# A change to a kernel

A Trainium2 kernel in Tile. Each change is traced through the code before it is run; then its result is given, and at the end why.

## The kernel

This version passes the check below.

~~~python
import math
from contextlib import ExitStack
import concourse.bass as bass
import concourse.tile as tile
from concourse import mybir
from concourse.masks import make_causal_mask, make_identity
from concourse._compat import with_exitstack
F32 = mybir.dt.float32
BF16 = mybir.dt.bfloat16
F32R = mybir.dt.float32r
I32 = mybir.dt.int32
AF = mybir.ActivationFunctionType
ALU = mybir.AluOpType
AX = mybir.AxisListType
PSUM = bass.MemoryType.PSUM
P = 128
GT = 4
EPS_LN = 1e-5
@with_exitstack
def two_layer_sandwich(
    ctx: ExitStack,
    tc: tile.TileContext,
    x,
    a0_wq,
    a0_bq,
    a0_wkv,
    a0_bkv,
    f0_w1,
    f0_w2,
    f0_w3,
    a1_wq,
    a1_wkv,
    a1_wc,
    f1_wg,
    f1_wu,
    f1_wd,
    rope_cos,
    rope_sin,
    ropeq_cos,
    ropeq_sin,
    out,
):
    nc = tc.nc
    B, T, D = x.shape
    NT = B * T // P
    NG = NT // GT
    TB = T // P
    DC = D // P
    GW = GT * P
    H0 = f0_w1.shape[1]
    HC = H0 // P
    FF = f1_wg.shape[1]
    NS = FF // (4 * P)
    xf = x.flatten_outer_dims().rearrange("(t p) d -> p t d", p=P)
    of = out.flatten_outer_dims().rearrange("(t p) d -> p t d", p=P)
    keep = ctx.enter_context(tc.tile_pool(name="keep", bufs=1))
    ps = ctx.enter_context(tc.tile_pool(name="ps", bufs=4, space=PSUM))
    n_o, n_ring = [0], [0]
    def ps_a(name):
        return ps.tile([P, 512], F32, tag="a", name=name)
    def ps_v(name):
        return ps.tile([P, 512], F32, tag="v", name=name, bufs=1)
    def ps_o(name):
        n_o[0] += 1
        if n_o[0] % 4 == 0:
            return ps_v(name)
        return ps.tile([P, 512], F32, tag="o", name=name, bufs=3)
    def ring(name, dtype=F32, shape=(P, 512)):
        n_ring[0] += 1
        if (n_ring[0] - 1) % 7 % 2:
            return ps.tile(list(shape), dtype, tag="o", name=name, bufs=3)
        return ps.tile(list(shape), dtype, tag="a", name=name)
    bank = [ps_a]
    ident = keep.tile([P, P], F32, tag="ident", name="ident")
    make_identity(nc, ident)
    ones = keep.tile([P, P], F32, tag="ones", name="ones")
    nc.gpsimd.memset(ones, 1.0)
    eps_t = keep.tile([P, 1], F32, tag="eps", name="eps_t")
    nc.gpsimd.memset(eps_t, EPS_LN)
    warm = keep.tile([P, 1], F32, tag="warm", name="warm")
    nc.scalar.activation(warm, eps_t, AF.Sqrt)
    x_sb = keep.tile([P, NT, D], F32, tag="x", name="x_sb")
    aw_stack, l0_stack, p0_stack = ExitStack(), ExitStack(), ExitStack()
    p0 = p0_stack.enter_context(tc.tile_pool(name="p0", bufs=1, side="right"))
    w0 = l0_stack.enter_context(tc.tile_pool(name="w0", bufs=1))
    s0 = l0_stack.enter_context(tc.tile_pool(name="s0", bufs=2))
    wq0 = p0.tile([P, DC, D], F32, tag="wq0", name="wq0")
    nc.scalar.dma_start(out=wq0, in_=a0_wq.rearrange("(c p) f -> p c f", p=P))
    wkv0 = p0.tile([P, DC, P], F32, tag="wkv0", name="wkv0")
    nc.scalar.dma_start(out=wkv0, in_=a0_wkv.rearrange("(c p) f -> p c f", p=P))
    w1 = w0.tile([P, DC, H0], F32R, tag="w1", name="w1")
    w2 = w0.tile([P, DC, H0], F32R, tag="w2", name="w2")
    w3 = w0.tile([P, HC, D], F32R, tag="w3", name="w3")
    def big(name, dtype):
        return s0.tile([P, DC * H0], dtype, tag="raw", name=name)
    def load_x(t0, t1):
        for t in range(t0, t1):
            nc.sync.dma_start(out=x_sb[:, t, :], in_=xf[:, t, :])
    def load_w(src, name):
        raw = big(f"raw_{name}", F32)
        s = src.rearrange("(c p) f -> p c f", p=P)
        n, f = s.shape[1:]
        for c in range(0, n, max(1, n // DC)):
            e = min(n, c + max(1, n // DC))
            nc.sync.dma_start(
                out=raw[:, c * f : e * f].rearrange("p (c f) -> p c f", f=f), in_=s[:, c:e, :]
            )
        return raw
    load_x(0, GT)
    bias = p0.tile([64, D + P], F32R, tag="bias", name="bias")
    ones_r = p0.tile([64, P], F32R, tag="ones_r", name="ones_r")
    braw = s0.tile([P, 2 * GW], F32, tag="hl", name="braw", bufs=4)[:64, : D + P]
    bhi = s0.tile([P, 2 * GW], F32R, tag="hl", name="bhi", bufs=4)[:64, : D + P]
    nc.gpsimd.memset(braw, 0.0)
    for row in (0, 32):
        nc.sync.dma_start(out=braw[row : row + 1, :D], in_=a0_bq.unsqueeze(0))
        nc.sync.dma_start(out=braw[row : row + 1, D:], in_=a0_bkv.unsqueeze(0))
    nc.gpsimd.tensor_copy(ones_r, ones[:64, :])
    nc.gpsimd.tensor_copy(bhi, braw)
    nc.gpsimd.tensor_tensor(bias, braw, bhi.bitcast(F32), ALU.subtract)
    nc.gpsimd.tensor_copy(bias[0:1, :], braw[0:1, :])
    raw1 = load_w(f0_w1, "w1")
    load_x(GT, 2 * GT)
    raw2 = load_w(f0_w2, "w2")
    load_x(2 * GT, NT)
    def ln_stats(pool, srcs, name, roots=True):
        n = len(srcs)
        st = pool.tile([P, n, 6], F32, tag=f"st{n}", name=f"st_{name}")
        mv = pool.tile([P, n, 2], F32, tag=f"mv{n}", name=f"mv_{name}", bufs=4)
        rs = pool.tile([P, n], F32, tag=f"rs{n}", name=f"rs_{name}", bufs=4)
        for k, s in enumerate(srcs):
            nc.vector.bn_stats(out=st[:, k, :], in_=s)
            nc.vector.bn_aggr(out=mv[:, k, :], in_=st[:, k, :])
        if roots:
            nc.scalar.activation(rs, mv[:, :, 1], AF.Sqrt, bias=eps_t)
            nc.vector.reciprocal(rs, rs)
            return mv, rs
        v = pool.tile([P, 2, n], F32, tag=f"nv{n}", name=f"nv_{name}", bufs=1)
        y = pool.tile([P, n], I32, tag=f"ny{n}", name=f"ny_{name}", bufs=1)
        nc.vector.tensor_scalar(v[:, 0, :], mv[:, :, 1], EPS_LN, None, ALU.add)
        nc.vector.tensor_scalar(y, v[:, 0, :].bitcast(I32), 1, None, ALU.logical_shift_right)
        nc.vector.tensor_scalar(rs.bitcast(I32), y, -1.0, 1597463007.0, ALU.mult, ALU.add)
        nc.vector.tensor_scalar(v[:, 0, :], v[:, 0, :], -0.5, None, ALU.mult)
        for _ in range(3):
            nc.vector.tensor_tensor(v[:, 1, :], rs, rs, ALU.mult)
            nc.vector.tensor_tensor(v[:, 1, :], v[:, 1, :], v[:, 0, :], ALU.mult)
            nc.vector.scalar_tensor_tensor(rs, v[:, 1, :], 1.5, rs, ALU.add, ALU.mult)
        return mv, rs
    def ln_apply(dst, src, mv, rs, k):
        nc.vector.tensor_scalar(
            dst, src, mv[:, k, 0:1], rs[:, k : k + 1], ALU.subtract, ALU.mult
        )
    def minus_mean(pool, mv, rs, n):
        nb = pool.tile([P, n], F32, tag=f"nb{n}", name=f"nb{n}")
        nc.vector.scalar_tensor_tensor(nb, mv[:, :, 0], -1.0, rs, ALU.mult, ALU.mult)
        return nb
    def transpose4(src, pt):
        for c in range(4):
            nc.tensor.transpose(pt[:, c * P : (c + 1) * P], src[:, c * P : (c + 1) * P], ident)
    def ln_residual(pool, src, t, name):
        mv, rs = ln_stats(pool, [src], name)
        tmp = pool.tile([P, D], F32, tag="tmp", name=f"tmp_{name}")
        ln_apply(tmp, src, mv, rs, 0)
        nc.gpsimd.tensor_tensor(x_sb[:, t, :], x_sb[:, t, :], tmp, ALU.add)
    NGRP, HPG, HD = 4, 8, 16
    NA = NGRP * HPG
    full = [P, NGRP, HPG, HD]
    ln0, scs, kvs = {}, {}, {}
    def l0_stats(g, ks=range(GT)):
        srcs = [x_sb[:, GT * g + k, :] for k in ks]
        mv, rs = ln_stats(s0, srcs, f"a0_{g}_{ks[0]}")
        for n, k in enumerate(ks):
            ln0[GT * g + k] = (mv, rs, n)
    xTs = {}
    def l0_pre(t):
        xn = s0.tile([P, D], F32, tag="xn", name=f"xna_{t}")
        ln_apply(xn, x_sb[:, t, :], *ln0.pop(t))
        pt = ps_o(f"pt_a0_{t}")
        transpose4(xn, pt)
        xTs[t] = p0.tile([P, DC, P], F32, tag="xT", name=f"xT_{t}", bufs=2)
        nc.scalar.copy(xTs[t].rearrange("p c t -> p (c t)"), pt)
    def l0_post(t):
        xT = xTs.pop(t)
        pq, pkv = ps_a(f"pq0_{t}"), ps_a(f"pkv0_{t}")
        for pa, c0, n, w in ((pq, 0, D, wq0), (pkv, D, P, wkv0)):
            for c in range(DC):
                nc.tensor.matmul(pa[:, :n], xT[:, c, :], w[:, c, :], start=(c == 0), stop=False)
            nc.tensor.matmul(pa[:, :n], ones_r, bias[:, c0 : c0 + n], start=False, stop=True)
        kv = p0.tile([P, NGRP, 2, HD], F32, tag="kv", name=f"kv_{t}", bufs=NT - GT)
        nc.scalar.copy(kv.rearrange("p g s d -> p (g s d)"), pkv[:, :P])
        qk = p0.tile([P, NGRP, HPG, HD], F32, tag="qk", name=f"qk_{t}", bufs=2)
        nc.vector.tensor_tensor(
            qk, pq.rearrange("p (g h d) -> p g h d", g=NGRP, h=HPG),
            kv[:, :, 0, :].unsqueeze(2).to_broadcast(full), ALU.mult,
        )
        g, k = divmod(t, GT)
        if k == 0:
            scs[g] = p0.tile([P, GT * NA, 1], F32, tag="sc", name=f"sc_{g}", bufs=NG)
        nc.vector.tensor_reduce(
            scs[g][:, k * NA : (k + 1) * NA, 0], qk.rearrange("p g h d -> p (g h) d"),
            AX.X, ALU.add,
        )
        kvs[t] = kv
    def l0_softmax(g):
        sc = scs.pop(g)
        mx = p0.tile([P, GT * NA], F32, tag="mx", name=f"mx_{g}", bufs=1)
        nc.vector.tensor_reduce(mx, sc, AX.X, ALU.max)
        at = p0.tile([P, GT * NA, 1], F32, tag="at", name=f"at_{g}", bufs=1)
        nc.vector.tensor_tensor(at, sc, mx.unsqueeze(2), ALU.subtract)
        nc.scalar.activation(at, at, AF.Exp, scale=1.0 / math.sqrt(HD))
        sm = p0.tile([P, GT * NA], F32, tag="mx", name=f"sm_{g}", bufs=1)
        nc.vector.tensor_reduce(sm, at, AX.X, ALU.add)
        nc.vector.reciprocal(sm, sm)
        nc.vector.tensor_tensor(at, at, sm.unsqueeze(2), ALU.mult)
        return at
    def l0_values(g, at):
        x = Half()
        x.ao = []
        for k in range(GT):
            ao = p0.tile([P, D], F32, tag="ao", name=f"ao_{g}_{k}", bufs=GT)
            nc.vector.tensor_tensor(
                ao.rearrange("p (g h d) -> p g h d", g=NGRP, h=HPG),
                at[:, k * NA : (k + 1) * NA, :]
                .rearrange("p (g h) o -> p g h o", g=NGRP).to_broadcast(full),
                kvs.pop(GT * g + k)[:, :, 1, :].unsqueeze(2).to_broadcast(full),
                ALU.mult,
            )
            x.ao.append(ao)
        x.mv, x.rs = ln_stats(s0, x.ao, f"ao_{g}")
        return x
    def l0_add(g, x):
        for k in range(GT):
            ln_apply(x.ao[k], x.ao[k], x.mv, x.rs, k)
            xt = x_sb[:, GT * g + k, :]
            nc.gpsimd.tensor_tensor(xt, xt, x.ao[k], ALU.add)
    class Half:
        pass
    NQC = H0
    def junk_tile(name):
        return s0.tile([P, 2, GW], F32, tag="hl", name=name, bufs=4).rearrange("p s t -> p (s t)").bitcast(BF16)
    def quant_sums(raw, name):
        part = s0.tile([P, DC], F32, tag="part", name=f"part_{name}")
        for c in range(DC):
            nc.scalar.activation(
                junk_tile(f"abs_{name}_{c}")[:, :NQC], raw[:, c * NQC : (c + 1) * NQC], AF.Abs,
                accum_out=part[:, c : c + 1],
            )
        return part
    def quant_limits(part, name, pt):
        nc.tensor.matmul(pt[:, :DC], ones, part, start=True, stop=True)
        tot = s0.tile([P, 1], F32, tag="tot", name=f"tot_{name}")
        nc.vector.tensor_reduce(tot, pt[:, :DC], AX.X, ALU.add)
        th = s0.tile([P, 2], F32, tag="th", name=f"th_{name}", bufs=3)
        half = 0.5 / (P * DC * NQC)
        nc.vector.tensor_scalar(th[:, 0:1], tot, half, 0.5e-8, ALU.mult, ALU.add)
        nc.vector.tensor_scalar(th[:, 1:2], th[:, 0:1], -1.0, None, ALU.mult)
        return th
    def quant_apply(wt, raw, th, c):
        w = raw[:, c * NQC : (c + 1) * NQC]
        neg = junk_tile(f"neg_{c}")[:, :NQC]
        nc.vector.tensor_scalar(neg, w, th[:, 1:2], None, ALU.is_lt)
        nc.vector.scalar_tensor_tensor(
            wt.rearrange("p c f -> p (c f)")[:, c * NQC : (c + 1) * NQC],
            w, th[:, 0:1], neg, ALU.is_gt, ALU.subtract,
        )
    def l0_xT_stats(g):
        x = Half()
        x.g = g
        x.mv, x.rs = ln_stats(s0, [x_sb[:, GT * g + k, :] for k in range(GT)], f"f0_{g}")
        x.T = big(f"xTg_{g}", F32R)[:, : 2 * DC * GW].rearrange("p (s c t) -> p s c t", s=2, c=DC)
        x.n = {}
        return x
    def l0_xT_norm(x, k):
        x.n[k] = s0.tile([P, D], F32, tag="xn", name=f"xnf_{x.g}_{k}")
        ln_apply(x.n[k], x_sb[:, GT * x.g + k, :], x.mv, x.rs, k)
    def l0_xT(x, ks, pts):
        for k, pt in zip(ks, pts):
            transpose4(x.n.pop(k), pt)
        for k, pt in zip(ks, pts):
            src = pt.rearrange("p (c t) -> p c t", c=DC)
            cols = slice(k * P, (k + 1) * P)
            nc.scalar.copy(x.T[:, 0, :, cols], src)
            nc.vector.tensor_tensor(
                x.T[:, 1, :, cols], src, x.T[:, 0, :, cols].bitcast(F32), ALU.subtract
            )
    def l0_hidden(g, hc, xT):
        cols = slice(hc * P, (hc + 1) * P)
        p1, p2 = ps_a(f"ph1_{g}_{hc}"), ps_a(f"ph2_{g}_{hc}")
        for pa, wt in ((p1, w1), (p2, w2)):
            for c in range(DC):
                for s in range(2):
                    nc.tensor.matmul(
                        pa, wt[:, c, cols], xT[:, s, c, :],
                        start=(c == 0 and s == 0), stop=(c == DC - 1 and s == 1),
                    )
        h = s0.tile([P, GW], F32, tag="h", name=f"h0_{g}_{hc}")
        nc.scalar.activation(h, p1, AF.Sigmoid)
        nc.vector.tensor_tensor(h, h, p2, ALU.mult)
        hl = s0.tile([P, 2, GW], F32R, tag="hl", name=f"hl0_{g}_{hc}", bufs=4)
        nc.scalar.copy(hl[:, 0, :], h)
        nc.gpsimd.tensor_tensor(hl[:, 1, :], h, hl[:, 0, :].bitcast(F32), ALU.subtract)
        return hl
    pos0 = {}
    def l0_out(g, hc, hl):
        if hc == 0:
            pos0[g] = [ps_o(f"po0_{g}_{k}") for k in range(GT)]
        for k in range(GT):
            for s in range(2):
                nc.tensor.matmul(
                    pos0[g][k], hl[:, s, k * P : (k + 1) * P], w3[:, hc, :],
                    start=(hc == 0 and s == 0), stop=(hc == HC - 1 and s == 1),
                )
        if hc == HC - 1:
            po = pos0.pop(g)
            mv, rs = ln_stats(s0, po, f"f0o_{g}")
            last = g == NG - 1
            if last:
                nb = minus_mean(s0, mv, rs, GT)
            for k in range(GT):
                tmp = s0.tile([P, D], F32, tag="xn", name=f"tmp_{g}_{k}")
                if last and k % 2:
                    nc.scalar.activation(
                        tmp, po[k], AF.Identity, scale=rs[:, k : k + 1], bias=nb[:, k : k + 1]
                    )
                else:
                    ln_apply(tmp, po[k], mv, rs, k)
                xt = x_sb[:, GT * g + k, :]
                eng = nc.vector if last and k % 2 else nc.gpsimd
                eng.tensor_tensor(xt, xt, tmp, ALU.add)
    NH, NKV, DK = 16, 4, 32
    REP = NH // NKV
    QK = D + NKV * DK
    NQ = T // GW
    dq = ctx.enter_context(
        tc.tile_pool(name="dq", bufs=B * NQ, space=bass.MemoryType.DRAM)
    )
    def transposed(src, pt, n=4):
        for c in range(n):
            nc.tensor.transpose(pt[:, c * P : (c + 1) * P], src[:, c * P : (c + 1) * P], ident)
    class Batch:
        pass
    class Task:
        pass
    def a1_start(b):
        st = Batch()
        st.b = b
        st.d, st.k, st.v = {}, {}, {}
        st.ln = {}
        st.oT = {}
        return st
    done = {}
    batches = {}
    def batch(b):
        if b not in batches:
            batches[b] = a1_start(b)
        return batches[b]
    def a1_stats(st, G):
        tiles = [x_sb[:, st.b * TB + G * GT + k, :] for k in range(GT)]
        mv, rs = ln_stats(aw, tiles, f"a1_{st.b}_{G}", roots=False)
        st.ln[G] = mv, rs, minus_mean(aw, mv, rs, GT)
    def project_parts(st, i, on_act=False):
        nm = f"{st.b}_{i}"
        h = Task()
        G, ig = divmod(i, GT)
        cols = slice(ig * P, (ig + 1) * P)
        def first():
            if ig == 0:
                st.d[G] = dq.tile([2, P, NKV + 1, GW], F32, tag="dq", name=f"dq_{nm}")
                if (st.b, G) == (0, 0):
                    st.v[G] = aw.tile([P, GT, NKV * DK], F32, tag="v0", name=f"v_{nm}")
                else:
                    st.v[G] = s1.tile([P, GT, NKV * DK], F32, tag="v", name=f"v_{nm}", bufs=3)
                if G not in st.ln:
                    a1_stats(st, G)
            mv, rs, nb = st.ln[G]
            xn = aw.tile([P, D], F32, tag="xn", name=f"xn1_{nm}")
            if on_act:
                nc.scalar.activation(
                    xn, x_sb[:, st.b * TB + i, :], AF.Identity, scale=rs[:, ig : ig + 1],
                    bias=nb[:, ig : ig + 1],
                )
            else:
                ln_apply(xn, x_sb[:, st.b * TB + i, :], mv, rs, ig)
            pt = bank[0](f"pxt_{nm}")
            transposed(xn, pt)
            h.xT = aw.tile([P, DC, P], F32, tag="xT", name=f"xT1_{nm}", bufs=2)
            nc.scalar.copy(h.xT.rearrange("p c t -> p (c t)"), pt)
        def second():
            pq = bank[0](f"pq1_{nm}")
            for c in range(DC):
                nc.tensor.matmul(
                    pq, h.xT[:, c, :], wq1[:, c, :], start=(c == 0), stop=(c == DC - 1)
                )
            pkv = bank[0](f"pkv1_{nm}")
            for c in range(DC):
                nc.tensor.matmul(
                    pkv[:, :256], h.xT[:, c, :], wkv1[:, c, :],
                    start=(c == 0), stop=(c == DC - 1),
                )
            nc.scalar.copy(st.v[G][:, ig, :], pkv[:, NKV * DK : 2 * NKV * DK])
            h.ra = aw.tile([P, NH + NKV, DK], F32, tag="ra", name=f"ra_{nm}", bufs=2)
            rb = aw.tile([P, NH + NKV, DK], F32, tag="rb", name=f"rb_{nm}")
            for h0, n, ps_qk, ct, sit in (
                (NH, NKV, pkv, cos_t, sin_t), (0, NH, pq, cosq_t, sinq_t)
            ):
                src = ps_qk[:, : n * DK].rearrange("p (h f) -> p h f", f=DK)
                ra_h, rb_h = h.ra[:, h0 : h0 + n, :], rb[:, h0 : h0 + n, :]
                nc.vector.tensor_tensor(
                    ra_h, src, ct[:, i, :].unsqueeze(1).to_broadcast([P, n, DK]), ALU.mult
                )
                half = [P, n, DK // 2]
                for par in range(2):
                    nc.vector.tensor_tensor(
                        rb_h[:, :, par::2], src[:, :, 1 - par :: 2],
                        sit[:, i, par::2].unsqueeze(1).to_broadcast(half), ALU.mult,
                    )
                nc.gpsimd.tensor_tensor(ra_h, ra_h, rb_h, ALU.add)
        def third():
            pq, pk = bank[0](f"pqT_{nm}"), bank[0](f"pkT_{nm}")
            ra = h.ra.rearrange("p h f -> p (h f)")
            transposed(ra[:, D:], pk, 1)
            transposed(ra, pq)
            hi, lo = [
                aw.tile([P, NKV + 1, P], F32R, tag=f"hl{n}", name=f"hl{n}_{nm}") for n in range(2)
            ]
            for pt, c0, c1 in ((pk, NKV, NKV + 1), (pq, 0, NKV)):
                src = pt[:, : (c1 - c0) * P].rearrange("p (c t) -> p c t", t=P)
                nc.scalar.copy(hi[:, c0:c1, :], src)
                nc.vector.tensor_tensor(
                    lo[:, c0:c1, :], src, hi[:, c0:c1, :].bitcast(F32), ALU.subtract
                )
            for n, half in enumerate((hi, lo)):
                nc.sync.dma_start(out=st.d[G][n, :, :, cols], in_=half.bitcast(F32))
        return [first, second, third]
    with tc.manual_schedule(engines={mybir.EngineType.PE}):
        l0_stats(0, range(1))
        l0_pre(0)
        l0_stats(0, range(1, GT))
        l0_pre(1)
        l0_post(0)
        part1 = quant_sums(raw1, "w1")
        th1 = quant_limits(part1, "w1", ps_o("psum_w1"))
        l0_pre(2)
        l0_post(1)
        l0_stats(1)
        l0_pre(3)
        quant_apply(w1, raw1, th1, 0)
        l0_post(2)
        l0_pre(4)
        quant_apply(w1, raw1, th1, 1)
        part2 = quant_sums(raw2, "w2")
        l0_post(3)
        l0_pre(5)
        quant_apply(w1, raw1, th1, 2)
        l0_post(4)
        th2 = quant_limits(part2, "w2", ps_o("psum_w2"))
        l0_stats(2)
        l0_pre(6)
        quant_apply(w1, raw1, th1, 3)
        raw3 = load_w(f0_w3, "w3")
        l0_post(5)
        l0_pre(7)
        at = l0_softmax(0)
        l0_post(6)
        l0_pre(8)
        ao = l0_values(0, at)
        l0_post(7)
        l0_pre(9)
        l0_add(0, ao)
        l0_post(8)
        l0_pre(10)
        l0_stats(3)
        l0_post(9)
        l0_pre(11)
        quant_apply(w2, raw2, th2, 0)
        l0_post(10)
        xs = l0_xT_stats(0)
        l0_pre(12)
        quant_apply(w2, raw2, th2, 1)
        l0_post(11)
        l0_pre(13)
        quant_apply(w2, raw2, th2, 2)
        l0_post(12)
        l0_pre(14)
        quant_apply(w2, raw2, th2, 3)
        part3 = quant_sums(raw3, "w3")
        l0_post(13)
        l0_pre(15)
        l0_xT_norm(xs, 0)
        l0_xT_norm(xs, 1)
        l0_post(14)
        l0_xT(xs, (0, 1), [ps_o(f"pt_f0_{k}") for k in (0, 1)])
        l0_xT_norm(xs, 2)
        l0_xT_norm(xs, 3)
        th3 = quant_limits(part3, "w3", ps_o("psum_w3"))
        l0_post(15)
        l0_xT(xs, (2, 3), [ps_o(f"pt_f0_{k}") for k in (2, 3)])
        pend = []
        def outs(n):
            for _ in range(n):
                l0_out(*pend.pop(0))
        for g in range(NG):
            nxt = None
            for hc in range(HC):
                pend.append((g, hc, l0_hidden(g, hc, xs.T)))
                if g == 0 and hc == 0:
                    for c in range(DC):
                        quant_apply(w3, raw3, th3, c)
                if hc == HC - 1:
                    outs(2)
                elif hc != 2 and (g > 0 or hc > 2):
                    outs(1)
                if g + 1 < NG:
                    if hc == 2:
                        at = l0_softmax(g + 1)
                        ao = l0_values(g + 1, at)
                    if hc == 3:
                        l0_add(g + 1, ao)
                    if hc == 4:
                        nxt = l0_xT_stats(g + 1)
                    if hc in (6, 7):
                        for k in (0, 1):
                            l0_xT_norm(nxt, 2 * (hc - 6) + k)
                    if hc in (7, 8):
                        ks = (2 * (hc - 7), 2 * (hc - 7) + 1)
                        l0_xT(nxt, ks, [ps_a(f"pt_f{g + 1}_{k}") for k in ks])
                else:
                    if hc == 0:
                        for G in range(NQ):
                            a1_stats(batch(0), G)
                        parts = [project_parts(batch(0), i) for i in range(GT)]
                    if 1 <= hc <= 2 * GT:
                        if hc % 2:
                            parts[hc // 2][0]()
                            if hc > 1:
                                parts[hc // 2 - 1][2]()
                        else:
                            parts[hc // 2 - 1][1]()
                    elif hc == 2 * GT + 1:
                        parts[GT - 1][2]()
                        done[0] = GT
                if g == NG - 2 and hc == 4:
                    p0_stack.close()
                    aw = aw_stack.enter_context(tc.tile_pool(name="aw", bufs=1, side="right"))
                    wq1 = aw.tile([P, DC, D], F32, tag="wq1", name="wq1")
                    wkv1 = aw.tile([P, DC, 256], F32, tag="wkv1", name="wkv1")
                    nc.sync.dma_start(out=wq1, in_=a1_wq.rearrange("(c p) f -> p c f", p=P))
                    nc.sync.dma_start(out=wkv1, in_=a1_wkv.rearrange("(c p) f -> p c f", p=P))
                    cos_t = aw.tile([P, TB, 32], F32, tag="cos", name="cos_t")
                    sin_t = aw.tile([P, TB, 32], F32, tag="sin", name="sin_t")
                    nc.sync.dma_start(out=cos_t, in_=rope_cos.rearrange("(t p) f -> p t f", p=P))
                    nc.sync.dma_start(out=sin_t, in_=rope_sin.rearrange("(t p) f -> p t f", p=P))
                    cosq_t = aw.tile([P, TB, 32], F32, tag="cosq", name="cosq_t")
                    sinq_t = aw.tile([P, TB, 32], F32, tag="sinq", name="sinq_t")
                    nc.sync.dma_start(out=cosq_t, in_=ropeq_cos.rearrange("(t p) f -> p t f", p=P))
                    nc.sync.dma_start(out=sinq_t, in_=ropeq_sin.rearrange("(t p) f -> p t f", p=P))
            xs = nxt
        outs(len(pend))
    l0_stack.close()
    at_stack = ExitStack()
    wc_pool = at_stack.enter_context(tc.tile_pool(name="wc", bufs=1))
    s1 = at_stack.enter_context(tc.tile_pool(name="s1", bufs=2))
    wc1 = wc_pool.tile([P, DC, D], F32, tag="wc1", name="wc1")
    nc.sync.dma_start(out=wc1, in_=a1_wc.rearrange("(c p) f -> p c f", p=P))
    identb = wc_pool.tile([P, P], BF16, tag="identb", name="identb")
    nc.vector.tensor_copy(identb, ident)
    cmaskb = wc_pool.tile([P, P], BF16, tag="cmaskb", name="cmaskb")
    cmask = s1.tile([P, D], F32, tag="xn", name="cmask", bufs=1)[:, :P]
    make_causal_mask(nc, cmask, mask_val=-3.0e38)
    nc.vector.tensor_copy(cmaskb, cmask)
    onesb = wc_pool.tile([P, P], BF16, tag="onesb", name="onesb")
    nc.gpsimd.memset(onesb, 1.0)
    pms = []
    for k in range(2):
        pm = wc_pool.tile([P, GT, REP, DK], BF16, tag=f"pm{k}", name=f"pm{k}")
        nc.gpsimd.memset(pm, 0.0)
        pms.append(pm)
    n_pm = 0
    def in_pieces(m, name):
        nonlocal n_pm
        pm = pms[n_pm % 2]
        n_pm += 1
        r1 = s1.tile([P, GT, REP], F32, tag="r1", name=f"r1_{name}")
        nc.vector.tensor_copy(pm[:, :, :, 0], m)
        nc.vector.tensor_tensor(r1, m, pm[:, :, :, 0], ALU.subtract)
        nc.vector.tensor_copy(pm[:, :, :, 1], r1)
        nc.vector.tensor_tensor(pm[:, :, :, 2], r1, pm[:, :, :, 1], ALU.subtract)
        return pm
    def pieces_T(pm, name):
        pt = ring(f"pmt_{name}", BF16, (P, GT, P))
        for ii in range(GT):
            nc.tensor.transpose(pt[:, ii, :], pm[:, ii, :, :].rearrange("p r f -> p (r f)"), identb)
        mT = s1.tile([P, GW], BF16, tag="mT", name=f"mT_{name}")
        nc.scalar.copy(mT, pt.rearrange("p i t -> p (i t)"))
        return mT
    def load_q(tk):
        tk.q = s1.tile([P, REP, GW], F32, tag="q4", name=f"q4_{tk.nm}", bufs=4)
        src = tk.st.d[tk.Q][:, :, tk.g, :].rearrange("s (r d) t -> s d r t", r=REP)
        for blk in range(4):
            nc.sync.dma_start(out=tk.q[blk * DK : (blk + 1) * DK], in_=src[blk % 2])
    def load_k(st, G):
        st.k[G] = s1.tile([P, NKV, GW], F32, tag="k4", name=f"k4_{st.b}_{G}", bufs=3)
        src = st.d[G][:, :, NKV, :].rearrange("s (g d) t -> s d g t", g=NKV)
        for blk in range(4):
            nc.sync.dma_start(out=st.k[G][blk * DK : (blk + 1) * DK], in_=src[blk // 2])
    def score_step(tk, ii, ch, heads):
        st, g, i = tk.st, tk.g, GT * tk.Q + ii
        k0 = ch * GW
        k1 = min(k0 + GW, (i + 1) * P)
        w = k1 - k0
        for r in heads:
            pa = ring(f"psc_{tk.nm}_{ii}_{ch}_{r}")
            nc.tensor.matmul(
                pa[:, :w], tk.q.bitcast(F32R)[:, r, ii * P : (ii + 1) * P],
                st.k[ch].bitcast(F32R)[:, g, :w],
                start=True, stop=True,
            )
            if k1 == (i + 1) * P:
                nc.tensor.matmul(
                    pa[:, w - P : w], identb, cmaskb, start=False, stop=True,
                    skip_group_check=True,
                )
            mx = tk.mx[:, ii, r, ch : ch + 1]
            nc.vector.tensor_reduce(mx, pa[:, :w], AX.X, ALU.max, negate=True)
            junk = s1.tile(
                [P, GW], BF16, tag="junk", name=f"junk_{tk.nm}_{ii}_{ch}_{r}", bufs=1
            )
            nc.scalar.activation(
                junk[:, :w], pa[:, :w], AF.Exp, bias=mx, accum_out=tk.sm[:, ii, r, ch : ch + 1]
            )
    LN2, R2 = math.log(2.0), math.sqrt(2.0)
    def minus_log(v, m, name):
        def tmp(tag, dtype=F32):
            return s1.tile([P, GT, REP], dtype, tag=tag, name=f"{tag}_{name}", bufs=1)
        vi = v.bitcast(I32)
        e, f = tmp("lge", I32), tmp("lgf", I32)
        ef, z, z2, p = tmp("lgw"), tmp("lgz"), tmp("lgy"), tmp("lgp")
        nc.vector.tensor_scalar(e, vi, 23, None, ALU.logical_shift_right)
        nc.vector.tensor_scalar(
            f, vi, 0x7FFFFF, 0x3F800000, ALU.bitwise_and, ALU.bitwise_or
        )
        fr = f.bitcast(F32)
        nc.vector.tensor_scalar(ef, e, -LN2, 126.5 * LN2, ALU.mult, ALU.add)
        nc.vector.tensor_scalar(z, fr, R2, None, ALU.add)
        nc.vector.reciprocal(z, z)
        nc.vector.scalar_tensor_tensor(z, fr, R2, z, ALU.subtract, ALU.mult)
        nc.vector.tensor_tensor(z2, z, z, ALU.mult)
        nc.vector.tensor_scalar(p, z2, 1.0 / 9.0, 1.0 / 7.0, ALU.mult, ALU.add)
        nc.vector.tensor_tensor(p, p, z2, ALU.mult)
        nc.vector.scalar_tensor_tensor(p, p, 1.0 / 5.0, z2, ALU.add, ALU.mult)
        nc.vector.scalar_tensor_tensor(p, p, 1.0 / 3.0, z2, ALU.add, ALU.mult)
        nc.vector.scalar_tensor_tensor(p, p, 1.0, z, ALU.add, ALU.mult)
        nc.vector.scalar_tensor_tensor(ef, p, -2.0, ef, ALU.mult, ALU.add)
        nc.vector.tensor_tensor(ef, ef, m, ALU.add)
        return ef
    def shifts(tk):
        m, sm = tk.mx[:, :, :, 0], tk.sm[:, :, :, 0]
        if tk.Q > 0:
            n = tk.Q + 1
            m = s1.tile([P, GT, REP], F32, tag="mfin", name=f"mfin_{tk.nm}")
            nc.vector.tensor_reduce(m, tk.mx[:, :, :, :n], AX.X, ALU.min)
            d = s1.tile([P, GT, REP, n], F32, tag="md", name=f"md_{tk.nm}")
            nc.vector.tensor_tensor(
                d, m.unsqueeze(3).to_broadcast([P, GT, REP, n]), tk.mx[:, :, :, :n], ALU.subtract
            )
            nc.scalar.activation(d, d, AF.Exp)
            nc.vector.tensor_tensor(d, d, tk.sm[:, :, :, :n], ALU.mult)
            sm = s1.tile([P, GT, REP], F32, tag="sfin", name=f"sfin_{tk.nm}")
            nc.vector.tensor_reduce(sm, d, AX.X, ALU.add)
        tk.pm = in_pieces(minus_log(sm, m, tk.nm), tk.nm)
    def maxima_T(tk):
        tk.mT = pieces_T(tk.pm, tk.nm)
    def prob_step(tk, j):
        st, g = tk.st, tk.g
        jj = j - GT * tk.Q
        c0 = max(jj, 0) * P
        pas = [ring(f"pst_{tk.nm}_{j}_{r}") for r in range(REP)]
        for r in range(REP):
            nc.tensor.matmul(
                pas[r][:, c0:],
                st.k[j // GT].bitcast(F32R)[:, g, (j % GT) * P : (j % GT + 1) * P],
                tk.q.bitcast(F32R)[:, r, c0:], start=True, stop=False,
            )
        for r in range(REP):
            rows = slice(DK * r, DK * r + DK)
            nc.tensor.matmul(
                pas[r][:, c0:], onesb[rows, :], tk.mT[rows, c0:], start=False, stop=True
            )
        for pr in range(2):
            p = s1.tile([P, 2, GW], F32, tag="pT", name=f"pT_{tk.nm}_{j}_{pr}", bufs=4)
            for e in range(2):
                nc.scalar.activation(p[:, e, c0:], pas[2 * pr + e][:, c0:], AF.Exp)
            if jj >= 0:
                nc.gpsimd.affine_select(
                    out=p[:, :, c0 : c0 + P], in_=p[:, :, c0 : c0 + P],
                    compare_op=ALU.is_ge, fill=0.0, base=0,
                    pattern=[[0, 2], [1, P]], channel_multiplier=-1,
                )
            tk.pT[j, pr] = p
    def value_step(tk, j):
        st, g = tk.st, tk.g
        c0 = max(j - GT * tk.Q, 0) * P
        last = GT * tk.Q + GT - 1
        if j == 0:
            tk.po = ps_v(f"po_{tk.nm}")
        for r in range(REP):
            nc.tensor.matmul(
                tk.po[DK * r : DK * r + DK, c0:], st.v[j // GT][:, j % GT, g * DK : (g + 1) * DK],
                tk.pT[j, r // 2][:, r % 2, c0:], start=(j == 0), stop=(j == last),
            )
        del tk.pT[j, 0], tk.pT[j, 1]
        if j == last:
            if g == 0:
                st.oT[tk.Q] = s1.tile([P, NKV, GW], F32, tag="oT", name=f"oT_{tk.nm}", bufs=1)
            nc.vector.tensor_copy(st.oT[tk.Q][:, g, :], tk.po)
    def output_parts(st, Q):
        def part(ii):
            nm = f"{st.b}_{Q}_{ii}"
            py = ring(f"py_{nm}")
            for c in range(DC):
                nc.tensor.matmul(
                    py, st.oT[Q][:, c, ii * P : (ii + 1) * P], wc1[:, c, :],
                    start=(c == 0), stop=(c == DC - 1),
                )
            mv, rs = ln_stats(s1, [py], f"y_{nm}", roots=False)
            xt = x_sb[:, st.b * TB + GT * Q + ii, :]
            tmp = s1.tile([P, D], F32, tag="xn", name=f"tmpy_{nm}", bufs=1)
            ln_apply(tmp, py, mv, rs, 0)
            nc.gpsimd.tensor_tensor(xt, xt, tmp, ALU.add)
        return [lambda ii=ii: part(ii) for ii in range(GT)]
    tasks = []
    for b in range(B):
        for Q in range(NQ):
            for g in range(NKV):
                tk = Task()
                tk.b, tk.Q, tk.g, tk.n, tk.nm = b, Q, g, len(tasks), f"{b}_{Q}_{g}"
                tk.pT = {}
                tasks.append(tk)
    due = {}
    def later(step, parts, apart=1):
        for k, f in enumerate(parts):
            due.setdefault(step + k * apart, []).append(f)
    w1a = None
    wg, wu = {}, {}
    wgv = f1_wg.rearrange("(c p) f -> p c f", p=P)
    wuv = f1_wu.rearrange("(c p) f -> p c f", p=P)
    def load_gate_up(pool, S):
        cols = slice(S * 4 * P, (S + 1) * 4 * P)
        for d, src, n in ((wg, wgv, "wg"), (wu, wuv, "wu")):
            d[S] = pool.tile([P, DC, 4 * P], F32, tag=f"{n}{S}", name=f"{n}{S}")
            nc.sync.dma_start(out=d[S], in_=src[:, :, cols])
    loaded = [0]
    def finish(b, i):
        done[b] = i + 1
    def load_upto(n):
        while loaded[0] < min(n, len(tasks)):
            tk = tasks[loaded[0]]
            tk.st = batch(tk.b)
            if done.get(tk.b, 0) < GT * (tk.Q + 1):
                return
            if tk.g == 0:
                load_k(tk.st, tk.Q)
            load_q(tk)
            loaded[0] += 1
    with tc.manual_schedule(engines={mybir.EngineType.PE}):
        s_steps = [
            (tk, ii, ch)
            for tk in tasks for ii in range(GT) for ch in range(tk.Q + 1)
        ]
        t_steps = [(tk, j) for tk in tasks for j in range(GT * tk.Q + GT)]
        first, s_end, n = {}, {}, 0
        for tk in tasks:
            first[tk.n] = n
            n += GT * (tk.Q + 1)
            s_end[tk.n] = n
        pos = 0
        def scores_up_to(n, step, between=lambda: None):
            nonlocal pos
            while pos < min(n, len(s_steps)):
                tk, ii, ch = s_steps[pos]
                if ii == 0 and ch == 0:
                    load_upto(tk.n + 2)
                    assert loaded[0] > tk.n
                    tk.mx = s1.tile([P, GT, REP, NQ], F32, tag="mxs", name=f"mxs_{tk.nm}", bufs=3)
                    tk.sm = s1.tile([P, GT, REP, NQ], F32, tag="sms", name=f"sms_{tk.nm}", bufs=3)
                score_step(tk, ii, ch, range(0, 2))
                between()
                score_step(tk, ii, ch, range(2, REP))
                pos += 1
                if pos == s_end[tk.n]:
                    shifts(tk)
                    later(first[tk.n] - 1, [lambda tk=tk: maxima_T(tk)])
        RATE = 4.0 / 3.0
        def wanted(step):
            return max(
                math.ceil(
                    s_end[tk.n]
                    - RATE * max(0, first[tk.n] - min(5, 3 + tk.n // 2) - step)
                )
                for tk in tasks
            )
        load_upto(2)
        parts = [project_parts(batch(0), i, on_act=True) for i in range(GT, 2 * GT)]
        parts[0][0]()
        for i in range(GT):
            parts[i][1]()
            if i + 1 < GT:
                parts[i + 1][0]()
            if i == 1:
                bank[0] = ring
            if i > 1:
                scores_up_to(i - 1, -2)
            parts[i][2]()
            finish(0, GT + i)
        scores_up_to(s_end[0], -2)
        scores_up_to(wanted(-1), -1)
        for f in due.pop(-1):
            f()
        n1 = first[NQ * NKV]
        begins = [(1, i, 4 + i * (n1 - 20) // TB) for i in range(TB)]
        for b, i, at in begins:
            hold = []
            def begin(b=b, i=i, hold=hold):
                hold.extend(project_parts(batch(b), i))
                hold[0]()
            def end(b=b, i=i, hold=hold):
                hold[2]()
                finish(b, i)
            later(at, [begin, lambda hold=hold: hold[1](), end])
        f1_first = Task()
        def f1_begin():
            nonlocal w1a
            aw_stack.close()
            w1a = ctx.enter_context(tc.tile_pool(name="w1a", bufs=1, side="right"))
            load_gate_up(w1a, 0)
            f1_first.xT = w1a.tile([P, DC, GW], F32, tag="xT0", name="xTg1_0")
            f1_first.mv, f1_first.rs = ln_stats(s1, [x_sb[:, k, :] for k in range(GT)], "f1_0", roots=False)
        def f1_tile(k):
            xn = s1.tile([P, D], F32, tag="xn", name=f"xnf1_{k}", bufs=1)
            ln_apply(xn, x_sb[:, k, :], f1_first.mv, f1_first.rs, k)
            pt = ring(f"ptf1_{k}")
            transposed(xn, pt)
            nc.scalar.copy(
                f1_first.xT[:, :, k * P : (k + 1) * P],
                pt.rearrange("p (c t) -> p c t", c=DC),
            )
        later(len(t_steps) - 3 * GT * NQ, [f1_begin])
        for k in range(GT):
            later(len(t_steps) - GT * NQ + k, [lambda k=k: f1_tile(k)])
        prev = []
        def values(step):
            if len(prev) < 2 and step < len(t_steps):
                return
            ptk, pj = prev.pop(0)
            value_step(ptk, pj)
            if pj == GT * ptk.Q + GT - 1 and ptk.g == NKV - 1:
                later(step + 1, output_parts(ptk.st, ptk.Q))
        for step, (tk, j) in enumerate(t_steps):
            prob_step(tk, j)
            prev.append((tk, j))
            waiting = [lambda: values(step)]
            def between():
                while waiting:
                    waiting.pop()()
            scores_up_to(wanted(step), step, between)
            between()
            for f in due.pop(step, []):
                f()
        values(len(t_steps))
        while due:
            step = min(due)
            for f in due.pop(step):
                f()
    at_stack.close()
    w1b = ctx.enter_context(tc.tile_pool(name="w1b", bufs=1))
    s2 = ctx.enter_context(tc.tile_pool(name="s2", bufs=2))
    for S in range(1, NS):
        load_gate_up(w1b, S)
    wd = w1b.tile([P, NS * 4, D], F32, tag="wd", name="wd")
    wdv = f1_wd.rearrange("(f p) d -> p f d", p=P)
    for S in range(NS):
        nc.sync.dma_start(out=wd[:, 4 * S : 4 * S + 4, :], in_=wdv[:, 4 * S : 4 * S + 4, :])
    def f1_hidden(g, S, xT):
        nm = f"{g}_{S}"
        h = s2.tile([P, 4, GW], F32, tag=f"h{S}", name=f"h1_{nm}", bufs=1)
        ab = s2.tile([P, 4, GW], F32, tag="ab", name=f"ab_{nm}", bufs=1)
        for j in range(4):
            cols = slice(j * P, (j + 1) * P)
            pg, pu = ring(f"pg1_{nm}_{j}"), ring(f"pu1_{nm}_{j}")
            for pa, wt in ((pg, wg[S]), (pu, wu[S])):
                for c in range(DC):
                    nc.tensor.matmul(
                        pa, wt[:, c, cols], xT[:, c, :], start=(c == 0), stop=(c == DC - 1)
                    )
            sg = s2.tile([P, GW], F32, tag="sg", name=f"sg1_{nm}_{j}")
            nc.scalar.activation(sg, pg, AF.Sigmoid)
            nc.vector.tensor_tensor(sg, sg, pg, ALU.mult)
            nc.vector.tensor_tensor(h[:, j, :], sg, pu, ALU.mult)
            nc.scalar.activation(ab[:, j, :], h[:, j, :], AF.Abs)
        g1 = s2.tile([P, 3, GW], BF16, tag="g1", name=f"g1_{nm}", bufs=1)
        g2 = s2.tile([P, 2, GW], BF16, tag="g2", name=f"g2_{nm}", bufs=1)
        g3 = s2.tile([P, GW], BF16, tag="g3", name=f"g3_{nm}", bufs=1)
        nc.vector.tensor_tensor(g1, ab[:, 0:3, :], ab[:, 1:4, :], ALU.is_ge)
        nc.vector.tensor_tensor(g2, ab[:, 0:2, :], ab[:, 2:4, :], ALU.is_ge)
        nc.vector.tensor_tensor(g3, ab[:, 0, :], ab[:, 3, :], ALU.is_ge)
        sa = s2.tile([P, 2, GW], BF16, tag="sa", name=f"sa_{nm}", bufs=1)
        sb = s2.tile([P, 2, GW], BF16, tag="sb", name=f"sb_{nm}", bufs=1)
        nc.vector.tensor_tensor(sa, g1[:, 0:2, :], g2, ALU.add)
        nc.vector.tensor_tensor(sb, g1[:, 1:3, :], g2, ALU.add)
        nc.vector.tensor_tensor(sa[:, 0, :], sa[:, 0, :], g3, ALU.add)
        nc.vector.tensor_tensor(sa[:, 1, :], sa[:, 1, :], g1[:, 0, :], ALU.subtract)
        nc.vector.tensor_tensor(sb[:, 0, :], g1[:, 2, :], sb[:, 0, :], ALU.subtract)
        nc.vector.tensor_tensor(sb[:, 1, :], sb[:, 1, :], g3, ALU.add)
        for j, (s, lim, op) in enumerate((
            (sa[:, 0, :], 2.0, ALU.is_ge), (sa[:, 1, :], 1.0, ALU.is_ge),
            (sb[:, 0, :], 0.0, ALU.is_ge), (sb[:, 1, :], 1.0, ALU.is_le),
        )):
            nc.vector.scalar_tensor_tensor(h[:, j, :], s, lim, h[:, j, :], op, ALU.mult)
        return h
    def f1_out(g, k, hs, po):
        t = GT * g + k
        for S in range(NS):
            for j in range(4):
                nc.tensor.matmul(
                    po, hs[S][:, j, k * P : (k + 1) * P], wd[:, 4 * S + j, :],
                    start=(S == 0 and j == 0), stop=(S == NS - 1 and j == 3),
                )
        ln_residual(s2, po, t, f"f1_{g}_{k}")
        nc.sync.dma_start(out=of[:, t, :], in_=x_sb[:, t, :])
    def f1_xT(g):
        xT = s2.tile([P, DC, GW], F32, tag="xTg", name=f"xTg1_{g}", bufs=1)
        tiles = [x_sb[:, GT * g + k, :] for k in range(GT)]
        mv, rs = ln_stats(s2, tiles, f"f1_{g}")
        for k in range(GT):
            xn = s2.tile([P, D], F32, tag="xn", name=f"xnf1_{g}_{k}")
            ln_apply(xn, tiles[k], mv, rs, k)
            pt = ring(f"ptf1_{g}_{k}")
            transpose4(xn, pt)
            nc.scalar.copy(
                xT[:, :, k * P : (k + 1) * P], pt.rearrange("p (c t) -> p c t", c=DC)
            )
        return xT
    xT = f1_first.xT
    for g in range(NG):
        hs = [f1_hidden(g, S, xT) for S in range(NS)]
        for k in range(GT):
            f1_out(g, k, hs, ring(f"po1_{g}_{k}"))
            if k == 1 and g + 1 < NG:
                xT = f1_xT(g + 1)
def kernel(
    L0_attn_x, L0_attn_Wq, L0_attn_bq, L0_attn_Wkv, L0_attn_bkv, L0_ffn_w1, L0_ffn_w2,
    L0_ffn_w3, L1_attn_q_w, L1_attn_kv_w, L1_attn_c_w, L1_ffn_w_gate, L1_ffn_w_up,
    L1_ffn_w_down,
):
    import numpy as np
    import concourse.bacc as bacc
    from concourse.bass_utils import run_bass_kernel_spmd
    def lay(a):
        return np.ascontiguousarray(a)
    def hidden_columns(w):
        w = np.asarray(w)
        d, f = w.shape
        return lay(w.reshape(d, f // 512, 128, 4).transpose(0, 1, 3, 2).reshape(d, f))
    t_len, dk = np.shape(L0_attn_x)[1], 32
    pairs = np.arange(dk // 2, dtype=np.float32)
    freqs = np.float32(1.0) / np.float32(10000.0) ** (np.float32(2.0) * pairs / np.float32(dk))
    ang = np.arange(t_len, dtype=np.float32)[:, None] * freqs[None, :]
    cos, sin = np.cos(ang), np.sin(ang)
    qs = np.float32(1.0) / np.sqrt(np.float32(dk))
    ins = {
        "x": lay(L0_attn_x),
        "a0_wq": lay(L0_attn_Wq),
        "a0_bq": lay(L0_attn_bq),
        "a0_wkv": lay(L0_attn_Wkv),
        "a0_bkv": lay(L0_attn_bkv),
        "f0_w1": lay(np.asarray(L0_ffn_w1).T),
        "f0_w2": lay(np.asarray(L0_ffn_w2).T),
        "f0_w3": lay(np.asarray(L0_ffn_w3).T),
        "a1_wq": lay(np.asarray(L1_attn_q_w).T),
        "a1_wkv": lay(np.asarray(L1_attn_kv_w).T),
        "a1_wc": lay(np.asarray(L1_attn_c_w).T),
        "f1_wg": hidden_columns(L1_ffn_w_gate),
        "f1_wu": hidden_columns(L1_ffn_w_up),
        "f1_wd": lay(hidden_columns(np.asarray(L1_ffn_w_down).T).T),
        "rope_cos": lay(np.repeat(cos, 2, axis=1).astype(np.float32)),
        "rope_sin": lay(np.stack([-sin, sin], axis=-1).reshape(t_len, dk).astype(np.float32)),
        "ropeq_cos": lay(np.repeat(cos * qs, 2, axis=1).astype(np.float32)),
        "ropeq_sin": lay(np.stack([-sin * qs, sin * qs], axis=-1).reshape(t_len, dk).astype(np.float32)),
    }
    nc = bacc.Bacc("TRN2", target_bir_lowering=False, num_devices=1)
    arrays, args = {}, []
    for name, a in ins.items():
        arrays[f"in_{name}"] = a
        args.append(
            nc.dram_tensor(f"in_{name}", a.shape, mybir.dt.from_np(a.dtype), kind="ExternalInput").ap()
        )
    shape = tuple(np.shape(L0_attn_x))
    args.append(nc.dram_tensor("out", shape, F32, kind="ExternalOutput").ap())
    with tile.TileContext(nc) as tc:
        two_layer_sandwich(tc, *args)
    r = run_bass_kernel_spmd(nc, [arrays], core_ids=[0])
    return r.results[0]["out"]
~~~

## The check

Each version is built for the chip and then run in the instruction-level simulator with its race detector on. The run must end, and the outputs must be finite and agree with the reference within bounds. A version can fail by a data race, a semaphore race, a deadlock, NaN or inf, wrong values, a read of memory that it has not written, or a refusal by the build. The simulator fills memory that was never written with NaN and refuses most reads of bytes that still belong to an earlier tile. Tile gives a tile its slot at its first write; tiles of one tag take their slots in the order in which the code first writes them, while other ready work may be reordered; a deadlock over slots is found when the kernel is built. The race detector takes semaphore waits and drains, with what follows from them, as order. Queue order serves between TensorE's matmuls and transposes, except in the row-tile case below; on another engine it does not order a compute instruction's write after an earlier compute instruction's read, whatever the distance. It also counts as data races, when nothing orders them, two engines on one PSUM bank and 32-partition quadrant, reads included; two matmuls from different row tiles of one tiling mode into one bank and quadrant; and two Pool instructions in which different Q7 cores both read or both write the same 16 partitions, the cores being counted from each operand's start partition. A wait on an engine's compute instruction covers its earlier compute instructions. Most reads of SBUF or PSUM bytes last written under another tensor's name are refused, padding included.

## Change 1, to the kernel above

~~~diff
--- before.py
+++ after.py
@@ -151,7 +151,7 @@
             dst, src, mv[:, k, 0:1], rs[:, k : k + 1], ALU.subtract, ALU.mult
         )
     def minus_mean(pool, mv, rs, n):
-        nb = pool.tile([P, n], F32, tag=f"nb{n}", name=f"nb{n}")
+        nb = pool.tile([P, n], F32, tag=f"nb{n}", name=f"nb{n}", bufs=4)
         nc.vector.scalar_tensor_tensor(nb, mv[:, :, 0], -1.0, rs, ALU.mult, ALU.mult)
         return nb
     def transpose4(src, pt):
@@ -312,12 +312,13 @@
                 )
         if hc == HC - 1:
             po = pos0.pop(g)
-            mv, rs = ln_stats(s0, po, f"f0o_{g}")
             last = g == NG - 1
+            pool = aw if last else s0
+            mv, rs = ln_stats(pool, po, f"f0o_{g}")
             if last:
-                nb = minus_mean(s0, mv, rs, GT)
+                nb = minus_mean(aw, mv, rs, GT)
             for k in range(GT):
-                tmp = s0.tile([P, D], F32, tag="xn", name=f"tmp_{g}_{k}")
+                tmp = pool.tile([P, D], F32, tag="xn", name=f"tmp_{g}_{k}", bufs=2)
                 if last and k % 2:
                     nc.scalar.activation(
                         tmp, po[k], AF.Identity, scale=rs[:, k : k + 1], bias=nb[:, k : k + 1]
@@ -325,8 +326,7 @@
                 else:
                     ln_apply(tmp, po[k], mv, rs, k)
                 xt = x_sb[:, GT * g + k, :]
-                eng = nc.vector if last and k % 2 else nc.gpsimd
-                eng.tensor_tensor(xt, xt, tmp, ALU.add)
+                nc.gpsimd.tensor_tensor(xt, xt, tmp, ALU.add)
     NH, NKV, DK = 16, 4, 32
     REP = NH // NKV
     QK = D + NKV * DK
@@ -366,14 +366,12 @@
         def first():
             if ig == 0:
                 st.d[G] = dq.tile([2, P, NKV + 1, GW], F32, tag="dq", name=f"dq_{nm}")
-                if (st.b, G) == (0, 0):
-                    st.v[G] = aw.tile([P, GT, NKV * DK], F32, tag="v0", name=f"v_{nm}")
-                else:
-                    st.v[G] = s1.tile([P, GT, NKV * DK], F32, tag="v", name=f"v_{nm}", bufs=3)
+                pool = aw if st.b == 0 else s1
+                st.v[G] = pool.tile([P, GT, NKV * DK], F32, tag="v", name=f"v_{nm}", bufs=NQ)
                 if G not in st.ln:
                     a1_stats(st, G)
             mv, rs, nb = st.ln[G]
-            xn = aw.tile([P, D], F32, tag="xn", name=f"xn1_{nm}")
+            xn = aw.tile([P, D], F32, tag="xn", name=f"xn1_{nm}", bufs=2)
             if on_act:
                 nc.scalar.activation(
                     xn, x_sb[:, st.b * TB + i, :], AF.Identity, scale=rs[:, ig : ig + 1],
@@ -399,12 +397,16 @@
                 )
             nc.scalar.copy(st.v[G][:, ig, :], pkv[:, NKV * DK : 2 * NKV * DK])
             h.ra = aw.tile([P, NH + NKV, DK], F32, tag="ra", name=f"ra_{nm}", bufs=2)
-            rb = aw.tile([P, NH + NKV, DK], F32, tag="rb", name=f"rb_{nm}")
-            for h0, n, ps_qk, ct, sit in (
-                (NH, NKV, pkv, cos_t, sin_t), (0, NH, pq, cosq_t, sinq_t)
+            rbs = [
+                aw.tile([P, NKV, DK], F32, tag="rbk", name=f"rbk_{nm}"),
+                aw.tile([P, D], F32, tag="xn", name=f"rbq_{nm}", bufs=2)
+                .rearrange("p (h f) -> p h f", f=DK),
+            ]
+            for h0, n, ps_qk, ct, sit, rb_h in (
+                (NH, NKV, pkv, cos_t, sin_t, rbs[0]), (0, NH, pq, cosq_t, sinq_t, rbs[1])
             ):
                 src = ps_qk[:, : n * DK].rearrange("p (h f) -> p h f", f=DK)
-                ra_h, rb_h = h.ra[:, h0 : h0 + n, :], rb[:, h0 : h0 + n, :]
+                ra_h = h.ra[:, h0 : h0 + n, :]
                 nc.vector.tensor_tensor(
                     ra_h, src, ct[:, i, :].unsqueeze(1).to_broadcast([P, n, DK]), ALU.mult
                 )
@@ -506,6 +508,10 @@
                 if g == 0 and hc == 0:
                     for c in range(DC):
                         quant_apply(w3, raw3, th3, c)
+                if g == NG - 1 and hc == HC - 1:
+                    parts[GT][1]()
+                    parts[GT + 1][0]()
+                    parts[GT + 1][1]()
                 if hc == HC - 1:
                     outs(2)
                 elif hc != 2 and (g > 0 or hc > 2):
@@ -528,7 +534,7 @@
                     if hc == 0:
                         for G in range(NQ):
                             a1_stats(batch(0), G)
-                        parts = [project_parts(batch(0), i) for i in range(GT)]
+                        parts = [project_parts(batch(0), i, on_act=i > GT + 1) for i in range(TB)]
                     if 1 <= hc <= 2 * GT:
                         if hc % 2:
                             parts[hc // 2][0]()
@@ -539,6 +545,7 @@
                     elif hc == 2 * GT + 1:
                         parts[GT - 1][2]()
                         done[0] = GT
+                        parts[GT][0]()
                 if g == NG - 2 and hc == 4:
                     p0_stack.close()
                     aw = aw_stack.enter_context(tc.tile_pool(name="aw", bufs=1, side="right"))
@@ -623,7 +630,7 @@
             mx = tk.mx[:, ii, r, ch : ch + 1]
             nc.vector.tensor_reduce(mx, pa[:, :w], AX.X, ALU.max, negate=True)
             junk = s1.tile(
-                [P, GW], BF16, tag="junk", name=f"junk_{tk.nm}_{ii}_{ch}_{r}", bufs=1
+                [P, GW], BF16, tag="junk", name=f"junk_{tk.nm}_{ii}_{ch}_{r}", bufs=3
             )
             nc.scalar.activation(
                 junk[:, :w], pa[:, :w], AF.Exp, bias=mx, accum_out=tk.sm[:, ii, r, ch : ch + 1]
@@ -800,18 +807,20 @@
                 for tk in tasks
             )
         load_upto(2)
-        parts = [project_parts(batch(0), i, on_act=True) for i in range(GT, 2 * GT)]
-        parts[0][0]()
-        for i in range(GT):
-            parts[i][1]()
-            if i + 1 < GT:
-                parts[i + 1][0]()
-            if i == 1:
-                bank[0] = ring
-            if i > 1:
-                scores_up_to(i - 1, -2)
+        for i in (GT, GT + 1):
             parts[i][2]()
-            finish(0, GT + i)
+            finish(0, i)
+        parts[GT + 2][0]()
+        parts[GT + 2][1]()
+        bank[0] = ring
+        parts[GT + 3][0]()
+        parts[GT + 3][1]()
+        scores_up_to(1, -2)
+        parts[GT + 2][2]()
+        finish(0, GT + 2)
+        scores_up_to(2, -2)
+        parts[GT + 3][2]()
+        finish(0, GT + 3)
         scores_up_to(s_end[0], -2)
         scores_up_to(wanted(-1), -1)
         for f in due.pop(-1):
~~~

### Trace

1. Hunks in order.
 - `minus_mean`: tag `nb4` gets `bufs=4`.
 - `l0_out`: for `last`, statistics, `nb` and `tmp` (tag `xn`, `bufs=2`) come from `aw` instead of `s0`; all residual adds go to `nc.gpsimd`.
 - `first()`: batch 0's `v` tiles come from `aw` (tag `v`, `bufs=NQ`), batch 1's from `s1` (now also NQ); `aw` `xn` gets two slots.
 - `second()`: `rb` is split into `rbk` [P,4,32] and `rbq`, which lives in tag `xn`.
 - Layer-0 loop: `parts[GT][1]`, `parts[GT+1][0]` and `[1]` at the last `hc`, `parts[GT][0]` at `hc == 9`; `parts` has TB entries.
 - `junk` gets three slots. The prologue of the second manual schedule is rearranged.

2. Sizes. D = 512 from the [P,512] banks. `l0_pre(15)` gives NT = 16 and NG = 4. `begins` with batch 1, and `parts` formerly over `range(GT, 2*GT)` for the rest of batch 0, fit B = 2, TB = 8, NQ = 2. H0 is not printed. `hc == 2 * GT + 1` must be reached for `done[0] = GT`, so HC >= 10. For HC = 12 the passing code's large tiles would be w0 72 KiB, raw 48, hl 16, xn and h 8, keep 33, p0 38, or 215 KiB, beyond the roughly 208 KiB the Trainium skill gives as usable. So HC is 10 or 11.

3. Does `parts[GT][1]()` run after `parts[GT][0]()`? The first stands at `hc == HC - 1` before the `outs` block, the second at hc = 9 in the later `elif`. With HC = 11 the order is hc 9: `[4][0]`, hc 10: `[4][1]`, `[5][0]`, `[5][1]`. With HC = 10 both fall in one trip in the wrong order and `h.xT` would be missing while the kernel is traced. H0 is not printed, so this remains a residual risk; H0 = 1408 (8/3 of 512, rounded up to 128) is the natural size.

4. Space with H0 = 1408, while `aw` lives beside w0 and s0.
 - keep: x 32768, ident 512, ones 512, eps and warm 64: 33856.
 - w0: 3 × 22528 = 67584.
 - s0: raw 45056, hl 16384, xn 4096, h 4096. Small tags padded to 32 bytes: st1/st3/st4 64+192+192, mv 3×128, rs 3×128, part 64, tot 64, th 96, together 1440. Sum 71072, `nb4` being gone from s0.
 - aw: wq1 8192, wkv1 4096, four tables 4096, v 4096, xn 4096, xT 4096, ra 5120, rbk 512, hl0 and hl1 5120, together 39424; st4 96, mv4 128, rs4 128, nv4 32, ny4 32, nb4 128, together 544. Sum 39968.
 - Total 212480 against 208 × 1024 = 212992: 512 bytes remain. It fits, tightly; any further reservation by the builder is not shown. The earlier peak with p0 (38912) was about 211488.

5. Space in the attention phase: `s1` loses one 2 KiB `v` slot and gains two 1 KiB `junk` slots, so it is level. `aw` grows by about 2 KiB, beside much less than w0 and s0 took. Closed.

6. Are `aw` and `s1` bound when used? `aw` is opened at g = 2, hc = 4, and `last` means g = 3. `pool = aw if st.b == 0 else s1` reaches `s1` only for batch 1, whose parts start at step 4 of the second schedule. `aw` replaces p0 after `p0_stack.close()`; the last p0 user is `l0_add(3, ao)` at g = 2, hc = 3. Closed.

7. Do the `nb4`, `mv4`, `rs4` slots keep live values? First writes in order: a1 G0, a1 G1 (hc 0), f0o_3, batch 1 G0, batch 1 G1. With four slots, only the fifth reuses one, that of batch 0 G0, whose last reader is `parts[3][0]` at hc 7. G1's `nb` is read by ACT in parts 6 and 7 and keeps slot 1. `st4` has one slot, but its readers are the `bn_aggr` just behind it. No cycle.

8. Tag `xn` in `aw`, two slots. Sequence near the end: xn4 (hc 9), rbq4, xn5, rbq5 (hc 10), tmp_3_0..3, xn6, rbq6, xn7, rbq7. Could a tile wait on a PE instruction placed after something that needs that tile? xn is released by four transposes in its own `first()`; rbq by the Pool add in its own `second()`; tmp by the Pool add into x_sb. Take rbq5: its slot may be rbq4's, whose release needs pq4, computed by `[4][1]` earlier in PE order. tmp_3_0 may take the slot of xn5, whose transposes precede the remaining `outs`. xn6 follows tmp_3_2, which needs `po[2]` complete, after `outs(len(pend))`; `parts[6][0]` is after that. Each wait points backwards.

9. Is `rbq` fully written under its own name before it is read? For n = 16 the two passes `rb_h[:, :, par::2]` fill even and odd elements of 16 × 32 = 512 columns; `rbk` fills 4 × 32. The Pool add then reads ra_h and rb_h. All operands are SBUF on Pool, which respects the rule that Pool has no PSUM access; the DVE product has one PSUM input. Bounds hold.

10. `ra` and `xT`, two slots each. ra4 takes ra2's slot and ra5 takes ra3's; `parts[3][2]` runs at hc 9, before `[5][1]`. ra4 and ra5 stay live until `parts[4][2]` and `[5][2]`, which now run before `parts[6][1]` writes ra6. xT6 needs xT4, consumed at hc 10. `hl0`/`hl1` have one slot each; third(4) and third(5) free them through their DMA stores. The chain holds.

11. PSUM. At hc 10, `bank[0]` is still `ps_a`: p1, p2, pq4, pkv4, pxt5, pq5, pkv5 rotate over four `a` slots. Their readers are sigmoid, multiplication, copies and rope, none waiting on later PE work. `pos0[3]` holds the three `o` slots and `v`, disjoint from `a`. `bank[0] = ring` starts at `parts[7][0]`, after `l0_out` has released `o`. The ring phase shifts, but any four consecutive ring tiles take at most three `a` and two `o`, so `prob_step`'s four live tiles fit. Closed.

12. Data order of the early projections. `parts[4][0]` reads x_sb tile 4 and G1's statistics; group 1 was finished in the trips of g = 2, and Tile orders the reads. `a1_stats` for G = 0, 1 at hc 0 is unchanged. The residual adds moved to Pool touch tiles 13 and 15, from tiles written by ACT; these are cross-engine accesses that Tile tracks. All Pool operands start at partition 0, so core ownership agrees.

13. `done` and loads. `done[0] = 4` at hc 9; `load_upto(2)` loads tasks 0 and 1 (Q = 0). `finish` then gives 5, 6, 7, 8 in order, so Q = 1 tasks load only after all eight stores to `st.d[1]` are written in code. `scores_up_to(1)` and `(2)` use only task 0.

14. Lifetime of batch 0's `v` in `aw`: `aw_stack.close()` runs in `f1_begin` at step 96 − 24 = 72; the last batch-0 value step is near step 49. Batch 1's projections end at step 30. Batch 1's two `v` tiles fill `s1`'s two slots without reuse. `junk` has no reader, so more slots only relax waits.

15. Weighing: no fault follows from the traced lines. The riskiest new access is `rbq` in the shared `xn` slots together with `tmp_3_k`, closed by step 8. The remaining risks are the 512-byte margin and HC = 10; both would stop the build. The forecast is a pass.

Verdict before the run: it passes the check (chance of passing: 83 in 100).

### Result

The version passed the check. It also gave the right result on a Trainium2 chip.

## Why change 1 passed

A near version was refused by the build:

~~~text
ValueError: Not enough space for pool "aw" with 42.9375 kb per partition, max_allocated=0 in MemoryType.SB. There was 39.375 kb per partition left
  Pool allocated at kernel.py:547
  line 1005, in kernel: two_layer_sandwich(tc, *args)
~~~

From that version to this one:

~~~diff
--- before.py
+++ after.py
@@ -152,5 +152,5 @@
         )
     def minus_mean(pool, mv, rs, n):
-        nb = pool.tile([P, n], F32, tag=f"nb{n}", name=f"nb{n}")
+        nb = pool.tile([P, n], F32, tag=f"nb{n}", name=f"nb{n}", bufs=4)
         nc.vector.scalar_tensor_tensor(nb, mv[:, :, 0], -1.0, rs, ALU.mult, ALU.mult)
         return nb
@@ -319,5 +319,5 @@
                 nb = minus_mean(aw, mv, rs, GT)
             for k in range(GT):
-                tmp = pool.tile([P, D], F32, tag="tmp" if last else "xn", name=f"tmp_{g}_{k}", bufs=2)
+                tmp = pool.tile([P, D], F32, tag="xn", name=f"tmp_{g}_{k}", bufs=2)
                 if last and k % 2:
                     nc.scalar.activation(
@@ -372,5 +372,5 @@
                     a1_stats(st, G)
             mv, rs, nb = st.ln[G]
-            xn = aw.tile([P, D], F32, tag="xn", name=f"xn1_{nm}")
+            xn = aw.tile([P, D], F32, tag="xn", name=f"xn1_{nm}", bufs=2)
             if on_act:
                 nc.scalar.activation(
@@ -398,10 +398,14 @@
             nc.scalar.copy(st.v[G][:, ig, :], pkv[:, NKV * DK : 2 * NKV * DK])
             h.ra = aw.tile([P, NH + NKV, DK], F32, tag="ra", name=f"ra_{nm}", bufs=2)
-            rb = aw.tile([P, NH + NKV, DK], F32, tag="rb", name=f"rb_{nm}")
-            for h0, n, ps_qk, ct, sit in (
-                (NH, NKV, pkv, cos_t, sin_t), (0, NH, pq, cosq_t, sinq_t)
+            rbs = [
+                aw.tile([P, NKV, DK], F32, tag="rbk", name=f"rbk_{nm}"),
+                aw.tile([P, D], F32, tag="xn", name=f"rbq_{nm}", bufs=2)
+                .rearrange("p (h f) -> p h f", f=DK),
+            ]
+            for h0, n, ps_qk, ct, sit, rb_h in (
+                (NH, NKV, pkv, cos_t, sin_t, rbs[0]), (0, NH, pq, cosq_t, sinq_t, rbs[1])
             ):
                 src = ps_qk[:, : n * DK].rearrange("p (h f) -> p h f", f=DK)
-                ra_h, rb_h = h.ra[:, h0 : h0 + n, :], rb[:, h0 : h0 + n, :]
+                ra_h = h.ra[:, h0 : h0 + n, :]
                 nc.vector.tensor_tensor(
                     ra_h, src, ct[:, i, :].unsqueeze(1).to_broadcast([P, n, DK]), ALU.mult
~~~

The riskiest place is the room for `aw`, opened while `w0` and `s0` still live. The near version needed 42.9375 KiB (43968 bytes) where 39.375 KiB (40320) were left.

The shown lines account for the difference:
- Its `tmp` tag cost two 2048-byte slots (4096). Here `tmp_3_k` uses tag `xn`.
- Its `rb` cost 2560. `rbk` costs 512, and the q half `rbq` also uses `xn`.
- In return, `xn` grows by 2048 and `nb4` from 32 to 128.

The result is 43968 - 4096 - 2048 + 2048 + 96 = 39968, which leaves 352 bytes. The rule, that a pool must fit the space left when it opens, comes from the message.

Sharing is safe because each slot wait points backwards. Each release depends only on earlier PE work, and `xn6` follows `tmp_3_2`.

`bufs=4` on `nb4` matters too. With one slot, the last group's `nb` would wait for parts 6 and 7 to read G1's `nb`. `rbq6`, written before `xn7`, would wait for `tmp_3_3`, which needs that `nb`: a likely cycle, not run.

The trace in hindsight. Step 4 decided it: its `aw` sum, 39968 bytes, agrees exactly with the message less the differing lines. Its "512 bytes remain" is false: the message's 40320 leaves 352. The trace's own fixed pools (172512) would leave 40480 under 208 KiB; the build offered 160 less, for a reason not printed. Step 15 repeats the "512-byte margin". Steps 3 and 4 rested on the unprinted H0, guessed as 1408. The space left fits that value and not 1280, which would leave 10240 bytes more, so the HC = 10 doubt of step 3 is settled, as is the space doubt. Steps 7 and 8 give sound reasons for the slot waits.

To carry over. When tiles move into a pool opened beside others, add up its tags in bytes against the space left, then check that tiles merged into one tag to save room release their slots without needing later work.
